# A change to a kernel

A Trainium2 kernel in raw Bass. Each change is traced through the code before it is run; then its result is given, and at the end why.

## The inputs

From the reference program:

~~~python
kernel_name = 'mk_audio_tower_d1_tok_audfeat256_r4_81ca60'
~~~

The reference program's inputs, by name, type and shape:

~~~text
x: float32 [16, 750, 64]
L0_tok_W_in: float32 [2, 64, 64]
L0_tok_b_in: float32 [2, 64]
L0_tok_W_out: float32 [2, 64, 64]
L0_tok_b_out: float32 [2, 64]
L0_tok_core_diag: float32 [64]
L0_tok_conv_filter: float32 [15]
L0_attn_ln_g: float32 [64]
L0_attn_ln_b: float32 [64]
L0_attn_fwd_w_ih: float32 [192, 64]
L0_attn_fwd_w_hh: float32 [192, 64]
L0_attn_fwd_b_ih: float32 [192]
L0_attn_fwd_b_hh: float32 [192]
L0_attn_rev_w_ih: float32 [192, 64]
L0_attn_rev_w_hh: float32 [192, 64]
L0_attn_rev_b_ih: float32 [192]
L0_attn_rev_b_hh: float32 [192]
L0_attn_gate_w: float32 [64, 128]
L0_attn_gate_b: float32 [64]
L0_attn_out_w: float32 [64, 64]
L0_attn_out_b: float32 [64]
L0_ffn_Wq_pk: float32 [64, 512]
L0_ffn_pk_keys: float32 [2, 64, 8, 32]
L0_ffn_Wq: float32 [64, 512]
L0_ffn_keys_table: float32 [32768, 64]
L0_ffn_values_table: float32 [32768, 64]
L0_ffn_Wo: float32 [512, 64]
~~~

## The kernel

This version passes the check below. Parts that the changes do not touch are left out, as marked.

~~~python
from contextlib import ExitStack
import numpy as np
import concourse.bass as bass
from concourse import mybir
ALU = mybir.AluOpType
ACT = mybir.ActivationFunctionType
AX_X = mybir.AxisListType.X
F32 = mybir.dt.float32
U32 = mybir.dt.uint32
B, T_IN, D = 16, 750, 64
TAPS, STRIDE = 15, 2
T = (T_IN - 1) // STRIDE + 1
PAD = TAPS // 2
PAIRS = B // 2
H, K, NK = 8, 16, 64
TT = 125
NT = T // TT
BLK = T_IN // TT
EPS = 1e-5
LOWEST = -3.0e38
HK = H * K
SEGMENTS = []
for _a in range(K):
    _nb = K // (_a + 1)
    if SEGMENTS and SEGMENTS[-1][2] == _nb:
        SEGMENTS[-1][1] += 1
    else:
        SEGMENTS.append([_a, 1, _nb])
CAND = sum(na * nb for _, na, nb in SEGMENTS)
GROUP = 5
NG = TT // GROUP
FIELDS = [
    ("ident", 128), ("mean", 128), ("vecs", 4 + 3 + TAPS + 3), ("gatew", 64), ("diff", 64),
    ("pickrev", 64), ("outw", 64), ("mask8", H), ("iota", CAND), ("causal", T + TT),
    ("headoff", H), ("wq", 512), ("wo", 512),
]
EARLY = [
    ("win0", 128), ("win1", 128), ("wout1", 128), ("wout0", 128), ("wih", 192), ("whh", 192),
    ("bih", 192), ("bhh", 192), ("dirsel", 2 * B), ("wqpkT", 256), ("keys", 1024),
]
WIDTH = sum(w for _, w in FIELDS)
EARLY_WIDTH = sum(w for _, w in EARLY)
V_BTOK, V_CORE, V_LNG, V_LNB, V_FILT = 0, 4, 5, 6, 7
V_GATEB = V_FILT + TAPS
V_OUTB = V_GATEB + 1
V_EPS = V_OUTB + 1
def fields(tensor, names):
    views, at = {}, 0
    for name, width in names:
        views[name] = tensor[:, at:at + width]
        at += width
    return views
def build(nc, x, pack, early, table, out):
    resid = nc.dram_tensor("resid", (B, D, T), F32).ap()
    with ExitStack() as ctx:
        cst = ctx.enter_context(nc.sbuf_tensor("cst", [128, WIDTH], F32))
        hist = ctx.enter_context(nc.sbuf_tensor("hist", [128, T, B], F32))
        keymat = ctx.enter_context(nc.sbuf_tensor("keymat", [64, 1024], F32))
        ps = ctx.enter_context(nc.psum_tensor("ps", [128, 8, 512], F32))
        col = fields(cst, FIELDS)
        with ExitStack() as until_gru:
            def sb(name, shape):
                return until_gru.enter_context(nc.sbuf_tensor(name, shape, F32))
# ... lines 64 to 72 left out
def token_mixer(nc, x, packs, csts, col, core, steps, resid, ps):
    vec = col["vecs"]
    with ExitStack() as ctx:
        def sb(name, shape):
            return ctx.enter_context(nc.sbuf_tensor(name, shape, F32))
        def sem(name):
            return ctx.enter_context(nc.semaphore(name))
# ... lines 80 to 114 left out
        def _(sp):
            for dst, src in zip(csts, packs):
                sp.dma_start(dst[:], src[:]).then_inc(s_cst, 16)
            with sp.Fori(0, PAIRS // 2) as g:
                for u in range(2):
                    sp.wait_ge(s_tr, g * 2 + (u + 1))
                    for half in range(2):
                        src = x[bass.ds(g * 2 + (u + 8 * half), 1)].rearrange("o (p k) d -> p (o k) d", k=BLK)
                        sp.dma_start(xin[u][:, :, half, :], src).then_inc(s_x[u], 16)
        @block.tensor
        def _(pe):
            pe.wait_ge(s_cst, 32)
            nc.tensor.nop().then_inc(s_tr, 2)
            banks = [ps[:, 4 * u:4 * u + 4, :] for u in range(2)]
            def layer(g, u, k, weight, src):
                for j in range(2):
                    mm = nc.tensor.matmul(banks[u][:, 2 + j, 0:T], weight, src[:, j * T:(j + 1) * T],
                                          start=True, stop=True)
                mm.then_inc(s_mm, 1)
            def stat(u, bank, src):
                nc.tensor.matmul(banks[u][:, bank, 0:T], col["mean"], src[:, :],
                                 start=True, stop=True).then_inc(s_stat, 1)
            with pe.Fori(0, PAIRS // 2) as g:
                for u in range(2):
                    pe.wait_ge(s_x[u], g * 32 + 32)
                    pe.wait_ge(s_xn, g * 2 + (u + 1))
                    for k in range(BLK):
                        tr = nc.tensor.transpose(banks[u][:, k // 3, (k % 3) * TT:(k % 3 + 1) * TT],
                                                 xin[u][:, k].rearrange("p a d -> p (a d)"), col["ident"][0:TT, 0:TT])
                    tr.then_inc(s_tr, 1)
                for u in range(2):
                    pe.wait_ge(s_xT, g * 2 + (u + 1))
                    layer(g, u, 0, col["win0"], xT[u])
                for u in range(2):
                    pe.wait_ge(s_th, g * 8 + (u + 1))
                    layer(g, u, 1, col["win1"], one[u])
                for u in range(2):
                    pe.wait_ge(s_sq, g * 2 + (u + 1))
                    layer(g, u, 2, col["wout1"], one[u])
                for u in range(2):
                    pe.wait_ge(s_th, g * 8 + (4 + u + 1))
                    layer(g, u, 3, col["wout0"], two[u])
                for u in range(2):
                    pe.wait_ge(s_nrm, g * 6 + (u + 1))
                    stat(u, 0, hT[u])
                for u in range(2):
                    pe.wait_ge(s_csq, g * 4 + (u + 1))
                    stat(u, 1, sq[u])
                for u in range(2):
                    pe.wait_ge(s_nrm, g * 6 + (2 + u + 1))
                    stat(u, 0, nrm[u])
                for u in range(2):
                    pe.wait_ge(s_csq, g * 4 + (2 + u + 1))
                    stat(u, 1, sq[u])
        @block.scalar
        def _(act):
            act.wait_ge(s_cst, 32)
            nc.scalar.activation(core[:], vec[:, V_CORE:V_CORE + 1], ACT.Abs).then_inc(s_setup, 1)
            act.wait_ge(s_pad, 4)
            with act.Fori(0, PAIRS // 2) as g:
                def tanh(g, u, k, dst):
                    act.wait_ge(s_mm, g * 8 + (2 * k + u + 1))
                    src = ps[:, 4 * u + 2:4 * u + 4, 0:T]
                    nc.scalar.activation(dst.rearrange("p (a b) -> p a b", a=2), src, ACT.Tanh,
                                         bias=vec[:, V_BTOK + k:V_BTOK + k + 1]).then_inc(s_th, 1)
                for u in range(2):
                    tanh(g, u, 0, one[u][:, :])
                for u in range(2):
                    tanh(g, u, 1, two[u][:, :])
                for u in range(2):
                    tanh(g, u, 2, two[u][:, :])
                for u in range(2):
                    act.wait_ge(s_cen, g * 4 + (u + 1))
                    tanh(g, u, 3, padded[u][:, PAD:PAD + T_IN])
                for v in range(2):
                    for u in range(2):
                        act.wait_ge(s_cen, g * 4 + (2 + 2 * v + u + 1))
                        nc.scalar.activation(sq[u][:, :], cen[u][:, :], ACT.Square).then_inc(s_csq, 1)
                    for u in range(2):
                        act.wait_ge(s_stat, g * 8 + (4 * v + 2 + u + 1))
                        nc.scalar.activation(sd[u][:, :], ps[:, 4 * u + 1, 0:T], ACT.Sqrt,
                                             bias=vec[:, V_EPS:V_EPS + 1]).then_inc(s_sd, 1)
                for u in range(2):
                    act.wait_ge(s_xn, g * 2 + (2 + u + 1))
                    nc.scalar.copy(steps[0:64, :, bass.ds(g * 2 + u, 1)], xn[u][0:64, :].unsqueeze(2))
                    nc.scalar.copy(steps[64:128, :, bass.ds(g * 2 + (u + B), 1)], xn[u][0:64, ::-1].unsqueeze(2))
                    nc.scalar.copy(steps[0:64, :, bass.ds(g * 2 + (u + 8), 1)], xn[u][64:128, :].unsqueeze(2)).then_inc(s_put, 1)
        @block.gpsimd
        def _(pool):
            for u in range(2):
                nc.gpsimd.memset(padded[u][:, 0:PAD], 0.0).then_inc(s_pad, 1)
                nc.gpsimd.memset(padded[u][:, PAD + T_IN:], 0.0).then_inc(s_pad, 1)
            with pool.Fori(0, PAIRS // 2) as g:
                for u in range(2):
                    pool.wait_ge(s_xn, g * 2 + (2 + u + 1))
                    nc.gpsimd.tensor_copy(steps[64:128, :, bass.ds(g * 2 + (u + 8 + B), 1)], xn[u][64:128, ::-1].unsqueeze(2)).then_inc(s_put2, 1)
                    for half in range(2):
                        pool.dma_start(resid[bass.ds(g * 2 + (u + 8 * half), 1)].rearrange("o d t -> (o d) t"),
                                       res[u][64 * half:64 * half + 64, :]).then_inc(s_res[u], 16)
                for u in range(2):
                    pool.wait_ge(s_res[u], g * 32 + 32)
                    pool.sem_inc(s_free, 1)
        @block.vector
        def _(dve):
# ... lines 219 to 221 left out
            dve.wait_ge(s_setup, 1)
            nc.vector.nop().then_inc(s_xn, 2)
            nc.vector.nop().then_inc(s_cen, 2)
            nc.vector.nop().then_inc(s_put, 2)
            nc.vector.nop().then_inc(s_put2, 2)
            nc.vector.nop().then_inc(s_free, 2)
            dve.wait_ge(s_pad, 4)
            with dve.Fori(0, PAIRS // 2) as g:
# ... lines 230 to 236 left out
                for u in range(2):
                    dve.wait_ge(s_th, g * 8 + (2 + u + 1))
                    nc.vector.scalar_tensor_tensor(one[u][:, :], two[u][:, :], core[:], two[u][:, :],
                                                   ALU.mult, ALU.mult).then_inc(s_sq, 1)
                for k in range(TAPS):
                    for u in range(2):
# ... lines 243 to 245 left out
                        if k == 0:
                            dve.wait_ge(s_th, g * 8 + (6 + u + 1))
                            nc.vector.tensor_scalar(hT[u][:, :], taps, f, None, ALU.mult).then_inc(done, 1)
                        else:
                            dve.wait_ge(s_dve, g * (2 * TAPS) + (2 * (k - 1) + u + 1))
                            nc.vector.scalar_tensor_tensor(hT[u][:, :], taps, f, hT[u][:, :],
                                                           ALU.mult, ALU.add).then_inc(done, 1)
                for v in range(2):
                    for u in range(2):
# ... lines 255 to 261 left out
                    for u in range(2):
# ... lines 263 to 267 left out
                        nc.vector.tensor_tensor((nrm, xn)[v][u][:, :], cen[u][:, :], sd[u][:, :],
                                                ALU.mult).then_inc(s_nrm, 1)
                    if v == 0:
                        for u in range(2):
# ... lines 272 to 274 left out
                for u in range(2):
                    dve.wait_ge(s_nrm, g * 6 + (4 + u + 1))
                    dve.wait_ge(s_dve, g * (2 * TAPS) + (2 * TAPS - 2 + u + 1))
                    nc.vector.tensor_scalar(xn[u][:, :], xn[u][:, :], vec[:, V_LNG:V_LNG + 1], vec[:, V_LNB:V_LNB + 1],
                                            ALU.mult, ALU.add).then_inc(s_xn, 1)
UNROLL = 22
def gru(nc, col, steps, states, ps):
    N = 2 * B
    with ExitStack() as ctx:
        def sb(name, shape):
            return ctx.enter_context(nc.sbuf_tensor(name, shape, F32))
        def sem(name):
            return ctx.enter_context(nc.semaphore(name))
# ... lines 288 to 303 left out
        part = [ctx.enter_context(nc.sbuf_tensor(f"bias_part{i}", [128, 4, 64], BF16)) for i in range(3)]
        bias = ctx.enter_context(nc.sbuf_tensor("bias", [128, 4, 64], BF16))
        which = ctx.enter_context(nc.sbuf_tensor("which", [128, N], BF16))
        s_b = sem("g_bias_chain")
        BIAS_LINKS = 11
# ... lines 309 to 312 left out
        assert rounds * UNROLL == T - 1 and UNROLL % 2 == 0
        def run(eng, step):
            step(0, 0, True)
            with eng.Fori(0, rounds) as i:
                for j in range(UNROLL):
                    step(i * UNROLL + (j + 1), (j + 1) % 2, False)
        @block.tensor
        def _(pe):
            def step(s, k, first):
                xs = steps[:, bass.ds(s, 1), :].rearrange("p o b -> p (o b)")
                bank = [ps[0:64, 4 * k + q, 0:N] for q in range(4)]
                def add_bias(q):
                    return nc.tensor.matmul(bank[(0, 1, 3, 2)[q]], bias[:, q, :], which[:], start=True,
                                            stop=(first and q == 3))
                def add_input(q, gate, stop):
                    return nc.tensor.matmul(bank[q], wih[gate], xs, start=False, stop=stop)
                add_bias(2)
                add_input(3, 2, True)
                add_bias(0)
                mr = add_input(0, 0, first)
                mn = add_bias(3)
                add_bias(1)
                mz = add_input(1, 1, first)
                if first:
                    mr.then_inc(s_r, 1)
                    mn.then_inc(s_n, 1)
                    mz.then_inc(s_z, 1)
                    return
                pe.wait_ge(s_h, s * 2)
                nc.tensor.matmul(bank[0], whh[0], hmov[:, 1 - k, :], start=False, stop=True).then_inc(s_r, 1)
                nc.tensor.matmul(bank[2], whh[2], hmov[:, 1 - k, :], start=False, stop=True).then_inc(s_n, 1)
                nc.tensor.matmul(bank[1], whh[1], hmov[:, 1 - k, :], start=False, stop=True).then_inc(s_z, 1)
            pe.wait_ge(s_b, BIAS_LINKS)
            run(pe, step)
        @block.scalar
        def _(act):
            def step(s, k, first):
                act.wait_ge(s_r, s + 1)
                nc.scalar.activation(r[:, k, :], ps[0:64, 4 * k, 0:N], ACT.Sigmoid).then_inc(s_rs, 1)
                act.wait_ge(s_z, s + 1)
                nc.scalar.activation(z[:, k, :], ps[0:64, 4 * k + 1, 0:N], ACT.Sigmoid).then_inc(s_zs, 1)
                act.wait_ge(s_pre, s + 1)
                nc.scalar.activation(n[:, k, :], npre[:, k, :], ACT.Tanh).then_inc(s_ns, 1)
            run(act, step)
        @block.vector
        def _(dve):
            count = [0]
            def link(ins):
                count[0] += 1
                ins.then_inc(s_b, 1)
                dve.wait_ge(s_b, count[0])
            bih, bhh = (col[w].rearrange("p (g d) -> p g d", g=3) for w in ("bih", "bhh"))
            nc.vector.tensor_tensor(total[:, 0:2, :], bih[:, 0:2, :], bhh[:, 0:2, :], ALU.add)
            nc.vector.tensor_copy(total[:, 2, :], bih[:, 2, :])
            link(nc.vector.tensor_copy(total[:, 3, :], bhh[:, 2, :]))
            link(nc.vector.tensor_copy(part[0][:], total[:]))
            link(nc.vector.tensor_tensor(left[:], total[:], part[0][:], ALU.subtract))
            link(nc.vector.tensor_copy(part[1][:], left[:]))
            link(nc.vector.tensor_tensor(left[:], left[:], part[1][:], ALU.subtract))
            link(nc.vector.tensor_copy(part[2][:], left[:]))
            link(nc.vector.memset(bias[:], 0.0))
            for i in range(3):
                link(nc.vector.tensor_copy(bias[32 * i:32 * i + 32], part[i][32 * i:32 * i + 32]))
            nc.vector.memset(hmov[:], 0.0)
            link(nc.vector.tensor_copy(which[:], col["dirsel"]))
            assert count[0] == BIAS_LINKS
            def step(s, k, first):
                dve.wait_ge(s_rs, s + 1)
                dve.wait_ge(s_n, s + 1)
                nc.vector.tensor_tensor(rn[:, k, :], ps[0:64, 4 * k + 2, 0:N], r[:, k, :], ALU.mult).then_inc(s_rn, 1)
                dve.wait_ge(s_rn, s + 1)
                nc.vector.tensor_tensor(npre[:, k, :], rn[:, k, :], ps[0:64, 4 * k + 3, 0:N], ALU.add).then_inc(s_pre, 1)
                dve.wait_ge(s_zs, s + 1)
                nc.vector.tensor_scalar(omz[:, k, :], z[:, k, :], -1.0, 1.0, ALU.mult, ALU.add).then_inc(s_omz, 1)
                if first:
                    nc.vector.memset(zh[:, k, :], 0.0).then_inc(s_zh, 1)
                else:
                    dve.wait_ge(s_st, s)
                    nc.vector.tensor_tensor(zh[:, k, :], z[:, k, :], states[:, bass.ds(s - 1, 1), :].rearrange("p o b -> p (o b)"),
                                            ALU.mult).then_inc(s_zh, 1)
                dve.wait_ge(s_omz, s + 1)
                dve.wait_ge(s_ns, s + 1)
                nc.vector.tensor_tensor(m[:, k, :], omz[:, k, :], n[:, k, :], ALU.mult).then_inc(s_m, 1)
                dve.wait_ge(s_zh, s + 1)
                dve.wait_ge(s_m, s + 1)
                nc.vector.tensor_tensor(hmov[0:64, k, 0:B], m[:, k, 0:B], zh[:, k, 0:B], ALU.add).then_inc(s_h, 1)
                nc.vector.tensor_tensor(hmov[64:128, k, B:], m[:, k, B:], zh[:, k, B:], ALU.add).then_inc(s_h, 1)
                nc.vector.tensor_tensor(states[:, bass.ds(s, 1), :].rearrange("p o b -> p (o b)"), m[:, k, :], zh[:, k, :],
                                        ALU.add).then_inc(s_st, 1)
            run(dve, step)
def turn_and_fold(nc, col, states, hist, keymat, ps):
    with nc.semaphore("b_key_product") as s_mm, nc.semaphore("b_copied") as s_cp, nc.Block() as block:
        @block.tensor
        def _(pe):
            for k in range(4):
                last = nc.tensor.matmul(ps[0:64, k, 0:256], col["wqpkT"][:, k * 64:(k + 1) * 64],
                                        col["keys"][:, k * 256:(k + 1) * 256], start=True, stop=True)
            last.then_inc(s_mm, 1)
        @block.scalar
        def _(act):
            nc.scalar.copy(hist[0:64], states[:, :, 0:B]).then_inc(s_cp, 1)
            act.wait_ge(s_mm, 1)
            nc.scalar.copy(keymat[:].rearrange("p (k n) -> p k n", k=4), ps[0:64, 0:4, 0:256]).then_inc(s_cp, 1)
            act.wait_ge(s_cp, 3)
        @block.vector
        def _(dve):
            nc.vector.tensor_copy(hist[64:128], states[:, ::-1, B:]).then_inc(s_cp, 1)
            dve.wait_ge(s_cp, 3)
def attention(nc, cst, keymat, table, out, resid, hist, ps):
    vec = cst["vecs"]
    ident = cst["ident"]
    with ExitStack() as ctx:
        def sb(name, shape, dt=F32):
            return ctx.enter_context(nc.sbuf_tensor(name, shape, dt))
        def sem(name):
            return ctx.enter_context(nc.semaphore(name))
        rows = sb("rows", [128, TT, 2 * D])
        wmat = sb("wmat", [128, TT, H])
        wT = sb("wT", [128, NT, TT])
        idxT = sb("idxT", [128, NT, TT], U32)
        kvT = sb("kvT", [128, H, T])
        vout = sb("vout", [TT, NT, H * D])
        resb = sb("resb", [64, T])
        gate = sb("gate", [64, T])
        mix = sb("mix", [64, T])
        cen = sb("cen", [64, T])
# ... lines 439 to 441 left out
        top = sb("top", [TT, 16, K])
        topi = sb("topi", [TT, 16, K], U32)
        topf = sb("topf", [TT, 16, K])
        cs = sb("cs", [TT, H, CAND])
        ci = sb("ci", [TT, H, CAND])
        fin = sb("fin", [TT, H, K])
# ... lines 448 to 450 left out
        idxf = sb("idxf", [TT, H, K])
        ew = sb("ew", [TT, H, K])
        esum = sb("esum", [TT, H])
# ... lines 454 to 464 left out
        s_chain = sem("c_pre_vector_chain")
        s_cur = sem("c_row_promoted")
        s_fs, s_fsc, s_fk = sem("c_score_product"), sem("c_scores_copied"), sem("c_scores_used")
        s_fd = sem("c_front_vector_chain")
        s_hot = sem("c_one_hot_chain")
        s_few, s_fexp = sem("c_exponents_ready"), sem("c_exponentials")
        s_fi, s_ft, s_fT = sem("c_indices_and_weights"), sem("c_turned"), sem("c_turned_copied")
        s_g = [sem(f"c_gathered{g}") for g in range(NG)]
        s_wm, s_rf, s_ke = sem("c_weight_matrix"), sem("c_row_slots_used"), sem("c_kv_copied")
        s_av, s_avc, s_aq, s_aqc = sem("c_vout_product"), sem("c_vout_copied"), sem("c_q_product"), sem("c_q_copied")
        s_s, s_sm, s_nm, s_e = sem("c_sim"), sem("c_sim_masked"), sem("c_max_negated"), sem("c_exp")
        s_ri, s_dg, s_tp, s_tpc = sem("c_sum_inverted"), sem("c_scaled_identity"), sem("c_probs_turned"), sem("c_probs_copied")
        s_o, s_osb, s_out = sem("c_out_summed"), sem("c_out_copied"), sem("c_out_stored")
        block = ctx.enter_context(nc.Block())
        def nothing(*_):
            pass
        def run(eng, pre, front, turn, weigh, promote, gathered, attend):
            pre(0)
            for c in range(NT):
                front(c, 0, c)
                if c < NT - 1:
                    turn(c, c)
                if c == 0:
                    weigh(0, 0)
            with eng.Fori(0, B - 1) as n:
                promote(n)
                for c in range(NT):
                    gathered(n * NT + c, c)
                    turn(n * NT + (c + NT - 1), (c + NT - 1) % NT)
                    weigh(n * NT + (c + 1), (c + 1) % NT)
                    attend(n * NT + c, n, c, n * NT + (c + NT))
                    if c == 0:
                        pre(n + 1)
                    front(n * NT + (c + NT), n + 1, c)
            promote(B - 1)
            for c in range(NT):
                gathered((B - 1) * NT + c, c)
                if c == 0:
                    turn(B * NT - 1, NT - 1)
                if c < NT - 1:
                    weigh((B - 1) * NT + c + 1, c + 1)
                attend((B - 1) * NT + c, B - 1, c, B * NT)
        def settle(eng):
            eng.sem_inc(s_passed, 1)
        @block.sync
        def _(sp):
            sp.dma_start(resb[:], resid[0]).then_inc(s_rb, 16)
            def stores(n):
                for c in range(NT):
                    sp.wait_ge(s_osb, n * NT + (c + 2))
                    dst = out[bass.ds(n, 1), c * TT:(c + 1) * TT, :] if not isinstance(n, int) else out[n:n + 1, c * TT:(c + 1) * TT, :]
                    sp.dma_start(dst.rearrange("o t d -> (o t) d"), osb[:]).then_inc(s_out, 16)
            with sp.Fori(0, B - 1) as n:
                sp.wait_ge(s_ph, n + 1)
                sp.dma_start(resb[:], resid[bass.ds(n + 1, 1)].rearrange("o d t -> (o d) t")).then_inc(s_rb, 16)
                stores(n)
            stores(B - 1)
            sp.wait_ge(s_out, 16 * (B * NT + 1))
        @block.gpsimd
        def _(pool):
            with pool.Fori(0, B) as n:
                for c in range(NT):
                    pool.wait_ge(s_fT, n * NT + (c + 1))
                    for g in range(NG):
                        pool.wait_ge(s_rf, n * (NT * NG) + (c * NG + g + 1))
                        settle(pool)
                        for t in range(g * GROUP, (g + 1) * GROUP):
                            nc.gpsimd.indirect_dma_start(
                                out=rows[:, t, :], out_offset=None, in_=table[:, :],
                                in_offset=bass.IndirectOffsetOnAxis(ap=idxT[:, c, t:t + 1], axis=0),
                            ).then_inc(s_g[g], 16)
        @block.tensor
        def _(pe):
            def mm(out_, lhsT, rhs, start=True, stop=True):
                return nc.tensor.matmul(out_, lhsT, rhs, start=start, stop=stop)
            nc.tensor.nop().then_inc(s_rf, NG)
            def pre(b):
                hb = hist[:, :, bass.ds(b, 1)] if not isinstance(b, int) else hist[:, :, b:b + 1]
                hb = hb.rearrange("p t o -> p (t o)")
                mm(ps[0:64, 2, 0:T], cst["gatew"], hb)
                mm(ps[0:64, 3, 0:T], cst["diff"], hb)
                mm(ps[0:64, 4, 0:T], cst["pickrev"], hb).then_inc(s_p1, 1)
                pe.wait_ge(s_pt, b + 1)
                settle(pe)
                mm(ps[0:64, 5, 0:T], cst["outw"][0:64], mix[:]).then_inc(s_po, 1)
                pe.wait_ge(s_ph, b + 1)
                settle(pe)
                mm(ps[0:64, 2, 0:T], cst["mean"][0:64, 0:64], pre_h[:]).then_inc(s_pm, 1)
                pe.wait_ge(s_pq, b + 1)
                settle(pe)
                mm(ps[0:64, 3, 0:T], cst["mean"][0:64, 0:64], gate[:]).then_inc(s_pv, 1)
            def front(f, b, c):
                pe.wait_ge(s_pu, b + 1)
                if not (isinstance(f, int) and f == 0):
                    pe.wait_ge(s_fT, f)
                mm(ps[0:TT, 2, :], pre_u[:, c * TT:(c + 1) * TT], keymat[:, 0:512])
                mm(ps[0:TT, 3, :], pre_u[:, c * TT:(c + 1) * TT], keymat[:, 512:1024]).then_inc(s_fs, 1)
            def turn(f, c):
                pe.wait_ge(s_fi, f + 1)
                nc.tensor.transpose(ps[:, 2, 0:TT], idxf[:].rearrange("p h k -> p (h k)"), ident[0:TT, 0:TT])
                nc.tensor.transpose(ps[:, 2, 128:128 + TT], ew[:].rearrange("p h k -> p (h k)"),
                                    ident[0:TT, 0:TT]).then_inc(s_ft, 1)
            def gathered(q, c):
                pe.wait_ge(s_wm, q + 1)
                pe.wait_ge(s_ke, q + 1)
                for g in range(NG):
                    pe.wait_ge(s_g[g], (q + 1) * (16 * GROUP))
                    for t in range(g * GROUP, (g + 1) * GROUP):
                        last = mm(ps[:, t // 64, (t % 64) * H:(t % 64 + 1) * H], rows[:, t, :], wmat[:, t, :])
                    last.then_inc(s_rf, 1)
            def attend(q, n, c, turned):
                pe.wait_ge(s_ke, q + 2)
                for h in range(H):
                    last = mm(ps[0:TT, 6, h * D:(h + 1) * D], kvT[64:128, h, c * TT:(c + 1) * TT],
                              cst["wo"][64:128, h * D:(h + 1) * D])
                last.then_inc(s_av, 1)
                pe.wait_ge(s_cur, n + 1)
                pe.wait_ge(s_fT, turned)
                settle(pe)
                for h in range(H):
                    last = mm(ps[0:64, 2 + h // 4, (h % 4) * TT:(h % 4 + 1) * TT], cst["wq"][0:64, h * D:(h + 1) * D],
                              cur_u[:, c * TT:(c + 1) * TT])
                last.then_inc(s_aq, 1)
                pe.wait_ge(s_aqc, q + 1)
                def sim(h):
                    if h >= 2:
                        pe.wait_ge(s_sm, q * H + (h - 1))
                    mm(ps[0:TT, 4 + h % 2, 0:(c + 1) * TT], qt[:, h, :], kvT[0:64, h, 0:(c + 1) * TT]).then_inc(s_s, 1)
                sim(0)
                for h in range(H):
                    if h + 1 < H:
                        sim(h + 1)
                    pe.wait_ge(s_dg, q * H + (h + 1))
                    if h == 0:
                        pe.wait_ge(s_avc, q + 1)
                    for j in range(c + 1):
                        last = mm(ps[0:TT, 6, j * TT:(j + 1) * TT], prob[:, h % 2, j * TT:(j + 1) * TT], dg[:, h % 2, :])
                    last.then_inc(s_tp, 1)
                    pe.wait_ge(s_tpc, q * H + (h + 1))
                    if h == 0:
                        pe.wait_ge(s_osb, q + 1)
                    for j in range(c + 1):
                        mm(ps[0:TT, 7, 0:D], probT[:, j * TT:(j + 1) * TT], vout[:, j, h * D:(h + 1) * D],
                           start=(h == 0 and j == 0), stop=False)
                mm(ps[0:TT, 7, 0:D], cur_h[:, c * TT:(c + 1) * TT], ident[0:64, 0:D], start=False).then_inc(s_o, 1)
            run(pe, pre, front, turn, nothing, nothing, gathered, attend)
        @block.scalar
        def _(act):
            def pre(b):
                act.wait_ge(s_p1, b + 1)
                nc.scalar.activation(gate[:], ps[0:64, 2, 0:T], ACT.Sigmoid, bias=vec[0:64, V_GATEB:V_GATEB + 1]).then_inc(s_pg, 1)
                act.wait_ge(s_pc, b + 1)
                nc.scalar.activation(gate[:], cen[:], ACT.Square).then_inc(s_pq, 1)
                act.wait_ge(s_pv, b + 1)
                nc.scalar.activation(mix[:], ps[0:64, 3, 0:T], ACT.Sqrt, bias=vec[0:64, V_EPS:V_EPS + 1]).then_inc(s_psd, 1)
            def front(f, b, c):
                act.wait_ge(s_fs, f + 1)
                if not (isinstance(f, int) and f == 0):
                    act.wait_ge(s_fk, f)
                flat = sc[:].rearrange("p g k -> p (g k)")
                nc.scalar.copy(flat[:, 0:512], ps[0:TT, 2, :])
                nc.scalar.copy(flat[:, 512:1024], ps[0:TT, 3, :]).then_inc(s_fsc, 1)
                act.wait_ge(s_few, f + 1)
                nc.scalar.activation(ew[:], ew[:], ACT.Exp).then_inc(s_fexp, 1)
            def promote(n):
                act.wait_ge(s_pu, n + 1)
                act.wait_ge(s_o, n * NT + 1)
                nc.scalar.copy(cur_h[:], pre_h[:])
                nc.scalar.copy(cur_u[:], pre_u[:]).then_inc(s_cur, 1)
            def gathered(q, c):
                act.wait_ge(s_rf, q * NG + 2 * NG)
                dst = kvT[:, :, c * TT:(c + 1) * TT]
                nc.scalar.copy(dst[:, :, 0:64], ps[:, 0, :].rearrange("p (t h) -> p h t", h=H))
                nc.scalar.copy(dst[:, :, 64:TT], ps[:, 1, 0:(TT - 64) * H].rearrange("p (t h) -> p h t", h=H)).then_inc(s_ke, 1)
            def attend(q, n, c, turned):
                act.wait_ge(s_av, q + 1)
                nc.scalar.copy(vout[:, c, :], ps[0:TT, 6, :]).then_inc(s_avc, 1)
                act.wait_ge(s_aq, q + 1)
                for j in range(2):
                    last = nc.scalar.mul(qt[:, 4 * j:4 * j + 4, :], ps[0:64, 2 + j, 0:4 * TT].rearrange("p (h t) -> p h t", h=4), D ** -0.5)
                last.then_inc(s_aqc, 1)
                J = (c + 1) * TT
                for h in range(H):
                    act.wait_ge(s_nm, q * H + (h + 1))
                    if h >= 2:
                        act.wait_ge(s_tp, q * H + (h - 1))
                    nc.scalar.activation(prob[:, h % 2, 0:J], sm[:, h % 2, 0:J], ACT.Exp, bias=mx[:, 1, h:h + 1],
                                         accum_out=mx[:, 2, h:h + 1]).then_inc(s_e, 1)
                    act.wait_ge(s_tp, q * H + (h + 1))
                    nc.scalar.copy(probT[:, 0:J], ps[0:TT, 6, 0:J]).then_inc(s_tpc, 1)
                act.wait_ge(s_o, q + 2)
                act.wait_ge(s_out, q * 16 + 16)
                nc.scalar.copy(osb[:], ps[0:TT, 7, 0:D]).then_inc(s_osb, 1)
            run(act, pre, front, nothing, nothing, promote, gathered, attend)
        @block.vector
        def _(dve):
            nc.vector.nop().then_inc(s_ke, 1)
            nc.vector.nop().then_inc(s_osb, 1)
            nc.vector.nop().then_inc(s_o, 1)
            nc.vector.nop().then_inc(s_out, 16)
            def pre(b):
                dve.wait_ge(s_pg, b + 1)
                nc.vector.tensor_tensor(mix[:], gate[:], ps[0:64, 3, 0:T], ALU.mult).then_inc(s_chain, 1)
                dve.wait_ge(s_chain, b * 3 + 1)
                nc.vector.tensor_tensor(mix[:], mix[:], ps[0:64, 4, 0:T], ALU.add).then_inc(s_pt, 1)
                dve.wait_ge(s_po, b + 1)
                dve.wait_ge(s_rb, b * 16 + 16)
                if not (isinstance(b, int) and b == 0):
                    dve.wait_ge(s_cur, b)
                nc.vector.scalar_tensor_tensor(pre_h[:], ps[0:64, 5, 0:T], vec[0:64, V_OUTB:V_OUTB + 1], resb[:],
                                               ALU.add, ALU.add).then_inc(s_ph, 1)
                dve.wait_ge(s_ph, b + 1)
                dve.wait_ge(s_pm, b + 1)
                nc.vector.tensor_tensor(cen[:], pre_h[:], ps[0:64, 2, 0:T], ALU.subtract).then_inc(s_pc, 1)
                dve.wait_ge(s_psd, b + 1)
                nc.vector.reciprocal(mix[:], mix[:]).then_inc(s_chain, 1)
                dve.wait_ge(s_pc, b + 1)
                dve.wait_ge(s_chain, b * 3 + 2)
                nc.vector.tensor_tensor(pre_u[:], cen[:], mix[:], ALU.mult).then_inc(s_pu, 1)
                nc.vector.nop().then_inc(s_chain, 1)
            LINKS = 18
            def front(f, b, c):
                count = [0]
                def link(ins):
                    count[0] += 1
                    ins.then_inc(s_fd, 1)
                    dve.wait_ge(s_fd, f * LINKS + count[0])
                def top16(values, best, where, groups):
                    settle(dve)
                    for g in range(groups):
                        last = nc.vector.max(best[:, g, 0:8], values[:, g, :])
                    link(last)
                    settle(dve)
                    for g in range(groups):
# ... lines 699 to 709 left out
                    return last
                dve.wait_ge(s_fsc, f + 1)
                top16(sc, top, topi, 16).then_inc(s_fk, 1)
                dve.wait_ge(s_fk, f + 1)
# ... lines 714 to 733 left out
                link(top16(cs, fin, posi, H))
                nc.vector.tensor_tensor(ew[:], fin[:], fin[:, :, 0:1].broadcast_to([TT, H, K]), ALU.subtract).then_inc(s_few, 1)
                link(nc.vector.tensor_copy(posf[:], posi[:]))
                for h in range(0, H, 2):
                    nc.vector.tensor_tensor(hot[:], posf[:, h:h + 2, :].unsqueeze(3).broadcast_to([TT, 2, K, CAND]),
                                            cst["iota"][0:TT].unsqueeze(1).unsqueeze(1).broadcast_to([TT, 2, K, CAND]),
                                            ALU.is_equal).then_inc(s_hot, 1)
                    dve.wait_ge(s_hot, f * 12 + (3 * (h // 2) + 1))
                    nc.vector.tensor_tensor(hot[:], hot[:], ci[:, h:h + 2, :].unsqueeze(2).broadcast_to([TT, 2, K, CAND]),
                                            ALU.mult).then_inc(s_hot, 1)
                    dve.wait_ge(s_hot, f * 12 + (3 * (h // 2) + 2))
                    nc.vector.tensor_reduce(idxf[:, h:h + 2, :], hot[:], AX_X, ALU.add).then_inc(s_hot, 1)
                    dve.wait_ge(s_hot, f * 12 + (3 * (h // 2) + 3))
                dve.wait_ge(s_fexp, f + 1)
                link(nc.vector.tensor_reduce(esum[:], ew[:], AX_X, ALU.add))
                link(nc.vector.reciprocal(esum[:], esum[:]))
                nc.vector.tensor_tensor(ew[:], ew[:], esum[:].unsqueeze(2).broadcast_to([TT, H, K]), ALU.mult).then_inc(s_fi, 1)
                while count[0] < LINKS:
                    count[0] += 1
                    nc.vector.nop().then_inc(s_fd, 1)
            def turn(f, c):
                dve.wait_ge(s_ft, f + 1)
                if not (isinstance(f, int) and f < NT):
                    dve.wait_ge(s_rf, f * NG - (NT - 2) * NG)
                nc.vector.tensor_copy(idxT[:, c, :], ps[:, 2, 0:TT])
                nc.vector.tensor_copy(wT[:, c, :], ps[:, 2, 128:128 + TT]).then_inc(s_fT, 1)
            def weigh(q, c):
                dve.wait_ge(s_rf, q * NG + NG)
                dve.wait_ge(s_fT, q + 1)
                nc.vector.tensor_tensor(wmat[:], wT[:, c, :].unsqueeze(2).broadcast_to([128, TT, H]),
                                        cst["mask8"].unsqueeze(1).broadcast_to([128, TT, H]), ALU.mult).then_inc(s_wm, 1)
            def attend(q, n, c, turned):
                J = (c + 1) * TT
                mask = cst["causal"][0:TT, T - c * TT:T + TT]
                def scaled_identity(h):
                    dve.wait_ge(s_e, q * H + (h + 1))
                    nc.vector.reciprocal(mx[:, 3, h:h + 1], mx[:, 2, h:h + 1]).then_inc(s_ri, 1)
                    dve.wait_ge(s_ri, q * H + (h + 1))
                    if h >= 2:
                        dve.wait_ge(s_tp, q * H + (h - 1))
                    nc.vector.tensor_scalar(dg[:, h % 2, :], ident[0:TT, 0:TT], mx[:, 3, h:h + 1], None,
                                            ALU.mult).then_inc(s_dg, 1)
                for h in range(H):
                    dve.wait_ge(s_s, q * H + (h + 1))
                    if h >= 2:
                        dve.wait_ge(s_e, q * H + (h - 1))
                    settle(dve)
                    nc.vector.tensor_tensor_reduce(sm[:, h % 2, 0:J], ps[0:TT, 4 + h % 2, 0:J], mask, 1.0, LOWEST,
                                                   ALU.add, ALU.max, mx[:, 0, h:h + 1]).then_inc(s_sm, 1)
                    dve.wait_ge(s_sm, q * H + (h + 1))
                    nc.vector.tensor_scalar(mx[:, 1, h:h + 1], mx[:, 0, h:h + 1], -1.0, None, ALU.mult).then_inc(s_nm, 1)
                    if h >= 1:
                        scaled_identity(h - 1)
                scaled_identity(H - 1)
            run(dve, pre, front, turn, weigh, nothing, nothing, attend)
def kernel(**inputs):
    from concourse.bacc import Bacc
    from concourse.bass_utils import run_bass_kernel_spmd
    pack, early = pack_constants(inputs)
    table = np.concatenate([inputs["L0_ffn_keys_table"], inputs["L0_ffn_values_table"]], axis=1)
    arrays = {"x_dram": np.ascontiguousarray(inputs["x"]), "pack_dram": pack, "early_dram": early,
              "table_dram": np.ascontiguousarray(table)}
    nc = Bacc("TRN2", target_bir_lowering=False, num_devices=1)
    args = [nc.dram_tensor(name, a.shape, mybir.dt.from_np(a.dtype), kind="ExternalInput").ap()
            for name, a in arrays.items()]
    result = nc.dram_tensor("out_dram", (B, T, D), F32, kind="ExternalOutput").ap()
    build(nc, *args, result)
    r = run_bass_kernel_spmd(nc, [arrays], core_ids=[0])
    return r.results[0]["out_dram"]
def pack_constants(inputs):
    w = {k[3:]: np.asarray(v) for k, v in inputs.items() if k != "x"}
    def two(a, b):
        z = np.zeros((128, 128), np.float32)
        z[0:64, 0:64], z[64:, 64:] = a, b
        return z
    def low(a):
        z = np.zeros((128, a.shape[1]), np.float32)
        z[0:a.shape[0]] = a
        return z
    def both(v):
        return np.concatenate([v, v])[:, None]
# ... lines 815 to 830 left out
    for side in ("ih", "hh"):
        f["w" + side] = np.concatenate([w[f"attn_fwd_w_{side}"].T, w[f"attn_rev_w_{side}"].T])
        rows = np.zeros((128, 192), np.float32)
        for i in (0, 32, 64):
            rows[i], rows[i + 1] = w[f"attn_fwd_b_{side}"], w[f"attn_rev_b_{side}"]
        f["b" + side] = rows
    f["gatew"] = w["attn_gate_w"].T
    eye = np.eye(64, dtype=np.float32)
    f["diff"] = np.concatenate([eye, -eye])
    f["pickrev"] = np.concatenate([0 * eye, eye])
    f["outw"] = low(w["attn_out_w"].T)
    f["mask8"] = np.repeat(np.eye(H, dtype=np.float32), K, axis=0)
    f["iota"] = np.broadcast_to(np.arange(CAND, dtype=np.float32), (128, CAND))
    tri = np.where(np.arange(128)[:, None] >= np.arange(TT)[None], 0.0, LOWEST).astype(np.float32)
    f["causal"] = np.concatenate([np.zeros((128, T), np.float32), tri], axis=1)
    f["headoff"] = np.broadcast_to(np.arange(H, dtype=np.float32) * NK * NK, (128, H))
    qpk = w["ffn_Wq_pk"].T.reshape(4, 128, 64)
    f["wqpkT"] = np.concatenate(list(qpk), axis=1)
    keys = np.zeros((2, 2, 4, 32, 4, 64), np.float32)
    for h in range(4):
        keys[:, :, h, :, h, :] = w["ffn_pk_keys"].reshape(2, 64, 2, 4, 32)[:, :, :, h].transpose(0, 2, 3, 1)
    f["keys"] = np.concatenate(list(keys.reshape(4, 128, 256)), axis=1)
    f["wq"] = low(w["ffn_Wq"])
    wo = np.zeros((128, 512), np.float32)
    wo[64:] = w["ffn_Wo"].reshape(8, 64, 64).transpose(1, 0, 2).reshape(64, 512)
    f["wo"] = wo
# ... lines 857 to 860 left out
~~~

## The check

Each version is built for the chip and then run in the instruction-level simulator with its race detector on. The run must end, and the outputs must be finite and agree with the reference within bounds. A version can fail by a data race, a semaphore race, a deadlock, NaN or inf, wrong values, a read of memory that it has not written, or a refusal by the build. The simulator fills memory that was never written with NaN and refuses most reads of bytes that still belong to an earlier tile.

## Change 1, to the kernel above

~~~diff
--- before.py
+++ after.py
@@ -27,11 +27,9 @@
     else:
         SEGMENTS.append([_a, 1, _nb])
 CAND = sum(na * nb for _, na, nb in SEGMENTS)
-GROUP = 5
-NG = TT // GROUP
 FIELDS = [
     ("ident", 128), ("mean", 128), ("vecs", 4 + 3 + TAPS + 3), ("gatew", 64), ("diff", 64),
-    ("pickrev", 64), ("outw", 64), ("mask8", H), ("iota", CAND), ("causal", T + TT),
+    ("pickrev", 64), ("outw", 64), ("iota", CAND), ("causal", T + TT),
     ("headoff", H), ("wq", 512), ("wo", 512),
 ]
 EARLY = [
@@ -426,10 +424,9 @@
             return ctx.enter_context(nc.sbuf_tensor(name, shape, dt))
         def sem(name):
             return ctx.enter_context(nc.semaphore(name))
-        rows = sb("rows", [128, TT, 2 * D])
-        wmat = sb("wmat", [128, TT, H])
-        wT = sb("wT", [128, NT, TT])
-        idxT = sb("idxT", [128, NT, TT], U32)
+        rows = sb("rows", [TT, HK, 2 * D])
+        wtok = sb("wtok", [TT, NT, HK])
+        idx = sb("idx", [TT, NT, HK], U32)
         kvT = sb("kvT", [128, H, T])
         vout = sb("vout", [TT, NT, H * D])
         resb = sb("resb", [64, T])
@@ -468,9 +465,9 @@
         s_fd = sem("c_front_vector_chain")
         s_hot = sem("c_one_hot_chain")
         s_few, s_fexp = sem("c_exponents_ready"), sem("c_exponentials")
-        s_fi, s_ft, s_fT = sem("c_indices_and_weights"), sem("c_turned"), sem("c_turned_copied")
-        s_g = [sem(f"c_gathered{g}") for g in range(NG)]
-        s_wm, s_rf, s_ke = sem("c_weight_matrix"), sem("c_row_slots_used"), sem("c_kv_copied")
+        s_fi = sem("c_indices_and_weights")
+        s_g = [sem(f"c_gathered{h}") for h in range(H)]
+        s_wm, s_rf, s_ke = sem("c_rows_weighted"), sem("c_row_slots_used"), sem("c_kv_copied")
         s_av, s_avc, s_aq, s_aqc = sem("c_vout_product"), sem("c_vout_copied"), sem("c_q_product"), sem("c_q_copied")
         s_s, s_sm, s_nm, s_e = sem("c_sim"), sem("c_sim_masked"), sem("c_max_negated"), sem("c_exp")
         s_ri, s_dg, s_tp, s_tpc = sem("c_sum_inverted"), sem("c_scaled_identity"), sem("c_probs_turned"), sem("c_probs_copied")
@@ -478,32 +475,22 @@
         block = ctx.enter_context(nc.Block())
         def nothing(*_):
             pass
-        def run(eng, pre, front, turn, weigh, promote, gathered, attend):
+        def run(eng, pre, front, promote, gathered, attend):
             pre(0)
             for c in range(NT):
                 front(c, 0, c)
-                if c < NT - 1:
-                    turn(c, c)
-                if c == 0:
-                    weigh(0, 0)
             with eng.Fori(0, B - 1) as n:
                 promote(n)
                 for c in range(NT):
                     gathered(n * NT + c, c)
-                    turn(n * NT + (c + NT - 1), (c + NT - 1) % NT)
-                    weigh(n * NT + (c + 1), (c + 1) % NT)
-                    attend(n * NT + c, n, c, n * NT + (c + NT))
+                    attend(n * NT + c, n, c)
                     if c == 0:
                         pre(n + 1)
                     front(n * NT + (c + NT), n + 1, c)
             promote(B - 1)
             for c in range(NT):
                 gathered((B - 1) * NT + c, c)
-                if c == 0:
-                    turn(B * NT - 1, NT - 1)
-                if c < NT - 1:
-                    weigh((B - 1) * NT + c + 1, c + 1)
-                attend((B - 1) * NT + c, B - 1, c, B * NT)
+                attend((B - 1) * NT + c, B - 1, c)
         def settle(eng):
             eng.sem_inc(s_passed, 1)
         @block.sync
@@ -524,20 +511,20 @@
         def _(pool):
             with pool.Fori(0, B) as n:
                 for c in range(NT):
-                    pool.wait_ge(s_fT, n * NT + (c + 1))
-                    for g in range(NG):
-                        pool.wait_ge(s_rf, n * (NT * NG) + (c * NG + g + 1))
+                    pool.wait_ge(s_fi, n * NT + (c + 1))
+                    for h in range(H):
+                        pool.wait_ge(s_rf, n * (NT * H) + (c * H + h + 1))
                         settle(pool)
-                        for t in range(g * GROUP, (g + 1) * GROUP):
+                        for k in range(h * K, (h + 1) * K):
                             nc.gpsimd.indirect_dma_start(
-                                out=rows[:, t, :], out_offset=None, in_=table[:, :],
-                                in_offset=bass.IndirectOffsetOnAxis(ap=idxT[:, c, t:t + 1], axis=0),
-                            ).then_inc(s_g[g], 16)
+                                out=rows[:, k, :], out_offset=None, in_=table[:, :],
+                                in_offset=bass.IndirectOffsetOnAxis(ap=idx[:, c, k:k + 1], axis=0),
+                            ).then_inc(s_g[h], 16)
         @block.tensor
         def _(pe):
             def mm(out_, lhsT, rhs, start=True, stop=True):
                 return nc.tensor.matmul(out_, lhsT, rhs, start=start, stop=stop)
-            nc.tensor.nop().then_inc(s_rf, NG)
+            nc.tensor.nop().then_inc(s_rf, H)
             def pre(b):
                 hb = hist[:, :, bass.ds(b, 1)] if not isinstance(b, int) else hist[:, :, b:b + 1]
                 hb = hb.rearrange("p t o -> p (t o)")
@@ -556,30 +543,25 @@
             def front(f, b, c):
                 pe.wait_ge(s_pu, b + 1)
                 if not (isinstance(f, int) and f == 0):
-                    pe.wait_ge(s_fT, f)
+                    pe.wait_ge(s_fsc, f)
                 mm(ps[0:TT, 2, :], pre_u[:, c * TT:(c + 1) * TT], keymat[:, 0:512])
                 mm(ps[0:TT, 3, :], pre_u[:, c * TT:(c + 1) * TT], keymat[:, 512:1024]).then_inc(s_fs, 1)
-            def turn(f, c):
-                pe.wait_ge(s_fi, f + 1)
-                nc.tensor.transpose(ps[:, 2, 0:TT], idxf[:].rearrange("p h k -> p (h k)"), ident[0:TT, 0:TT])
-                nc.tensor.transpose(ps[:, 2, 128:128 + TT], ew[:].rearrange("p h k -> p (h k)"),
-                                    ident[0:TT, 0:TT]).then_inc(s_ft, 1)
             def gathered(q, c):
-                pe.wait_ge(s_wm, q + 1)
                 pe.wait_ge(s_ke, q + 1)
-                for g in range(NG):
-                    pe.wait_ge(s_g[g], (q + 1) * (16 * GROUP))
-                    for t in range(g * GROUP, (g + 1) * GROUP):
-                        last = mm(ps[:, t // 64, (t % 64) * H:(t % 64 + 1) * H], rows[:, t, :], wmat[:, t, :])
+                for h in range(H):
+                    pe.wait_ge(s_wm, q * H + (h + 1))
+                    for k in range(K):
+                        last = mm(ps[:, h // 4, (h % 4) * TT:(h % 4 + 1) * TT], rows[:, h * K + k, :],
+                                  ident[0:TT, 0:TT], start=(k == 0), stop=(k == K - 1))
                     last.then_inc(s_rf, 1)
-            def attend(q, n, c, turned):
+            def attend(q, n, c):
                 pe.wait_ge(s_ke, q + 2)
                 for h in range(H):
                     last = mm(ps[0:TT, 6, h * D:(h + 1) * D], kvT[64:128, h, c * TT:(c + 1) * TT],
                               cst["wo"][64:128, h * D:(h + 1) * D])
                 last.then_inc(s_av, 1)
                 pe.wait_ge(s_cur, n + 1)
-                pe.wait_ge(s_fT, turned)
+                pe.wait_ge(s_fsc, min(q + NT, B * NT) if isinstance(q, int) else q + NT)
                 settle(pe)
                 for h in range(H):
                     last = mm(ps[0:64, 2 + h // 4, (h % 4) * TT:(h % 4 + 1) * TT], cst["wq"][0:64, h * D:(h + 1) * D],
@@ -607,7 +589,7 @@
                         mm(ps[0:TT, 7, 0:D], probT[:, j * TT:(j + 1) * TT], vout[:, j, h * D:(h + 1) * D],
                            start=(h == 0 and j == 0), stop=False)
                 mm(ps[0:TT, 7, 0:D], cur_h[:, c * TT:(c + 1) * TT], ident[0:64, 0:D], start=False).then_inc(s_o, 1)
-            run(pe, pre, front, turn, nothing, nothing, gathered, attend)
+            run(pe, pre, front, nothing, gathered, attend)
         @block.scalar
         def _(act):
             def pre(b):
@@ -632,11 +614,11 @@
                 nc.scalar.copy(cur_h[:], pre_h[:])
                 nc.scalar.copy(cur_u[:], pre_u[:]).then_inc(s_cur, 1)
             def gathered(q, c):
-                act.wait_ge(s_rf, q * NG + 2 * NG)
+                act.wait_ge(s_rf, q * H + 2 * H)
                 dst = kvT[:, :, c * TT:(c + 1) * TT]
-                nc.scalar.copy(dst[:, :, 0:64], ps[:, 0, :].rearrange("p (t h) -> p h t", h=H))
-                nc.scalar.copy(dst[:, :, 64:TT], ps[:, 1, 0:(TT - 64) * H].rearrange("p (t h) -> p h t", h=H)).then_inc(s_ke, 1)
-            def attend(q, n, c, turned):
+                nc.scalar.copy(dst[:, 0:4, :], ps[:, 0, 0:4 * TT].rearrange("p (h t) -> p h t", h=4))
+                nc.scalar.copy(dst[:, 4:8, :], ps[:, 1, 0:4 * TT].rearrange("p (h t) -> p h t", h=4)).then_inc(s_ke, 1)
+            def attend(q, n, c):
                 act.wait_ge(s_av, q + 1)
                 nc.scalar.copy(vout[:, c, :], ps[0:TT, 6, :]).then_inc(s_avc, 1)
                 act.wait_ge(s_aq, q + 1)
@@ -655,7 +637,7 @@
                 act.wait_ge(s_o, q + 2)
                 act.wait_ge(s_out, q * 16 + 16)
                 nc.scalar.copy(osb[:], ps[0:TT, 7, 0:D]).then_inc(s_osb, 1)
-            run(act, pre, front, nothing, nothing, promote, gathered, attend)
+            run(act, pre, front, promote, gathered, attend)
         @block.vector
         def _(dve):
             nc.vector.nop().then_inc(s_ke, 1)
@@ -682,7 +664,7 @@
                 dve.wait_ge(s_chain, b * 3 + 2)
                 nc.vector.tensor_tensor(pre_u[:], cen[:], mix[:], ALU.mult).then_inc(s_pu, 1)
                 nc.vector.nop().then_inc(s_chain, 1)
-            LINKS = 18
+            LINKS = 19
             def front(f, b, c):
                 count = [0]
                 def link(ins):
@@ -744,25 +726,23 @@
                     dve.wait_ge(s_hot, f * 12 + (3 * (h // 2) + 2))
                     nc.vector.tensor_reduce(idxf[:, h:h + 2, :], hot[:], AX_X, ALU.add).then_inc(s_hot, 1)
                     dve.wait_ge(s_hot, f * 12 + (3 * (h // 2) + 3))
+                link(nc.vector.tensor_copy(idx[:, c, :], idxf[:].rearrange("p h k -> p (h k)")))
                 dve.wait_ge(s_fexp, f + 1)
                 link(nc.vector.tensor_reduce(esum[:], ew[:], AX_X, ALU.add))
                 link(nc.vector.reciprocal(esum[:], esum[:]))
-                nc.vector.tensor_tensor(ew[:], ew[:], esum[:].unsqueeze(2).broadcast_to([TT, H, K]), ALU.mult).then_inc(s_fi, 1)
+                nc.vector.tensor_tensor(wtok[:, c, :].rearrange("p (h k) -> p h k", k=K), ew[:],
+                                        esum[:].unsqueeze(2).broadcast_to([TT, H, K]), ALU.mult).then_inc(s_fi, 1)
                 while count[0] < LINKS:
                     count[0] += 1
                     nc.vector.nop().then_inc(s_fd, 1)
-            def turn(f, c):
-                dve.wait_ge(s_ft, f + 1)
-                if not (isinstance(f, int) and f < NT):
-                    dve.wait_ge(s_rf, f * NG - (NT - 2) * NG)
-                nc.vector.tensor_copy(idxT[:, c, :], ps[:, 2, 0:TT])
-                nc.vector.tensor_copy(wT[:, c, :], ps[:, 2, 128:128 + TT]).then_inc(s_fT, 1)
-            def weigh(q, c):
-                dve.wait_ge(s_rf, q * NG + NG)
-                dve.wait_ge(s_fT, q + 1)
-                nc.vector.tensor_tensor(wmat[:], wT[:, c, :].unsqueeze(2).broadcast_to([128, TT, H]),
-                                        cst["mask8"].unsqueeze(1).broadcast_to([128, TT, H]), ALU.mult).then_inc(s_wm, 1)
-            def attend(q, n, c, turned):
+            def gathered(q, c):
+                dve.wait_ge(s_fi, q + 1)
+                for h in range(H):
+                    dve.wait_ge(s_g[h], (q + 1) * (16 * K))
+                    group = rows[:, h * K:(h + 1) * K, :]
+                    nc.vector.tensor_tensor(group, group, wtok[:, c, h * K:(h + 1) * K].unsqueeze(2).broadcast_to([TT, K, 2 * D]),
+                                            ALU.mult).then_inc(s_wm, 1)
+            def attend(q, n, c):
                 J = (c + 1) * TT
                 mask = cst["causal"][0:TT, T - c * TT:T + TT]
                 def scaled_identity(h):
@@ -785,7 +765,7 @@
                     if h >= 1:
                         scaled_identity(h - 1)
                 scaled_identity(H - 1)
-            run(dve, pre, front, turn, weigh, nothing, nothing, attend)
+            run(dve, pre, front, nothing, gathered, attend)
 def kernel(**inputs):
     from concourse.bacc import Bacc
     from concourse.bass_utils import run_bass_kernel_spmd
@@ -839,7 +819,6 @@
     f["diff"] = np.concatenate([eye, -eye])
     f["pickrev"] = np.concatenate([0 * eye, eye])
     f["outw"] = low(w["attn_out_w"].T)
-    f["mask8"] = np.repeat(np.eye(H, dtype=np.float32), K, axis=0)
     f["iota"] = np.broadcast_to(np.arange(CAND, dtype=np.float32), (128, CAND))
     tri = np.where(np.arange(128)[:, None] >= np.arange(TT)[None], 0.0, LOWEST).astype(np.float32)
     f["causal"] = np.concatenate([np.zeros((128, T), np.float32), tri], axis=1)
~~~

### Trace

1. Hunks in order.
 - Constants: `GROUP`, `NG` and field `mask8` go.
 - SBUF: `rows` becomes [125,128,128]; `wmat`, `wT`, `idxT` are replaced by `wtok` [125,3,128] and `idx` [125,3,128] U32.
 - Semaphores: `s_ft`, `s_fT` go; `s_g` has 8 members; `s_wm` counts 8 per chunk.
 - `run`: `turn` and `weigh` go, `attend` loses an argument.
 - Pool: waits on `s_fi` and `s_rf`, gathers 16 slots per head.
 - PE: the nop adds 8; `front` and `attend` wait on `s_fsc`; `gathered` accumulates in banks 0 and 1.
 - ACT: `gathered` waits q*8+16 and copies head-major.
 - DVE: `LINKS` 19, a copy into `idx`, product into `wtok`, a new in-place `gathered`.
 - Packing: `mask8` goes.

2. Names and space. NT is 3 (T=375). `rows` grows from 64000 to 65536 bytes per partition, `wtok` and `idx` grow 36 bytes each, and `wmat` frees 4000, so usage shrinks. The three `run` calls each pass six arguments matching `(eng, pre, front, promote, gathered, attend)`. No printed line still uses `turned`, `NG`, `s_fT` or `mask8`. The omitted parts of pack_constants and front are unseen.

3. Does the arithmetic keep its meaning? Before, head h and token t received the sum over k of weight times row through `wmat`. Now `group * wtok[...]` scales row (t, h*16+k), and `mm(..., rows[:, h*K+k, :], ident[0:TT,0:TT])` gives out[d,t] = scaled row[t,k,d], summed over 16 values of k. lhsT is [125,128], rhs [125,125], out [128,125]. The shapes agree, and d stays on partitions with keys at 0..63 and values at 64..127. Flattening `p h k -> p (h k)` gives h*16+k in both `idx` and `wtok`. Token t sits on partition t for both, since `idxf` and `ew` are [TT,H,K].

4. PSUM groups. Columns are (h%4)*125, ending at 500 of 512, in banks h//4 = 0 and 1. `start=(k == 0)` at h=1 clears bits over all of bank 0, where h=0 has data. Is head 0 harmed? The PSUM page of the Trainium skill says only bits are cleared, not data. Head 0 has issued all 16 matmuls, and matmuls complete in order, so nothing accumulates there again. Within head 1, k=0 overwrites and k=1..15 add. All 128 output partitions are written, so no partial quadrant matters. The sums survive.

5. Evacuation. ACT at q=0 waits `s_rf` 16 = 8 from the nop + 8 groups; at q=1, 24; at q=47, 392 = 8+384. The sources `ps[:, 0, 0:500]` and `ps[:, 1, 0:500]` become [128,4,125], equal to `dst[:, 0:4, :]` and `dst[:, 4:8, :]`. PE at q waits `s_ke` q+1; the DVE nop gives the first 1, ACT's q-1 copy the next. The final copy's increment covers the first copy, as ACT is strict FIFO and both precede it. PE therefore does not write banks 0 or 1 under ACT's read.

6. Gather slots. Pool for q=0 waits `s_rf` 1..8, met by the nop. For q=1, h=0 it waits 9, which is PE's group 0 of q=0; for q=47, h=7 it waits 384. Rewriting rows of head h follows PE's last read of that head, and PE waited `s_wm` q*8+h+1, so it follows DVE's in-place write too. `s_g[h]` gets 16 DMAs * 16 = 256 per chunk; DVE waits (q+1)*256. Could a DMA of q+1 fill a missing count of q? It is issued only after `s_rf`, which needs `s_wm`, which needs the whole 256 of q. No. The last wait is 12288, against 3840 before, so a small doubt remains there.

7. `idx` lifetime. Fronts 0,1,2 write slots 0,1,2. Pool waits `s_fi` q+1, incremented by the `wtok` product, and the `idx` copy was waited for earlier by `link`. Front q+3 rewrites slot c. DVE order in the loop is `gathered(q)`, `attend(q)`, then `front(q+3)`. `gathered(q)` waits for all eight `s_g` at full count, so every DMA reading slot c has landed. At q=0: all 128 DMAs are done before front 3 writes slot 0. The reuse is ordered. The operand is a [125,1] U32 offset AP and the output is 125 by 128 fp32; the DMA page allows partition counts that are not multiples of 16.

8. DVE read-after-write. `idxf` is reduced under `s_hot` and waited for before `link(tensor_copy(idx...))`. `esum` is linked twice, and `ew` comes from ACT under `s_fexp`. `wtok` for q is read after `dve.wait_ge(s_fi, q + 1)`. The in-place product reads and writes the same elements through the same pattern, with both inputs starting at partition 0, so the quadrant hang on the VectorE page is not formed. `tensor_tensor` has no 2-port mode that would split the pattern.

9. With PE's turning removed, who protects `idxf` and `ew`? Their readers are now DVE only (besides ACT's Exp, fenced by `s_few` and `s_fexp`). The next front's writes to them come after links and waits, well behind the product incrementing `s_fi`, on a strict FIFO engine. `wtok[:, c]` is rewritten by front q+3, after the eight products of `gathered(q)` and the whole of `attend(q)`, whose first score waits for PE's chain through `s_ke`, `s_rf` and `s_wm`.

10. Banks 2 and 3. Front f writes them after `s_fsc` f, meaning ACT copied the scores of f-1. On PE, attend q comes after fronts 0..q+2, and waits `s_fsc` q+3. At q=0 this is 3; at q=44 it is 47; at q=45, 46, 47 `min` gives 48, the total. No wait overshoots. `attend` then waits `s_aqc` q+1, so ACT's q copy ends before PE's pre or front writes banks 2 and 3. After pre, front waits `s_pu` b+1, and `pre_u` comes after ACT's Sqrt read bank 3 and DVE's subtract read bank 2. DVE no longer reads bank 2 for turning. Every reader is covered.

11. `pre_u` and `pre_h`. Does dropping turn let DVE rewrite `pre_u` under PE's front? DVE's own front f waited `s_fsc` f+1, hence `s_fs` f+1, before going to pre(n+1). `promote` reads them and DVE waits `s_cur`. This closes.

12. Links. One `link` is added and `LINKS` is 19. The old count was at most 18, since a greater count would have run past the per-front base; the loop pads to 19. The left-out top16 is unchanged.

13. Deadlock by hand. Prologue: all do pre(0) and fronts 0..2. Front 1 on PE waits `s_fsc` 1, from ACT; ACT's front 1 waits `s_fk` 1 from DVE's front 0. Pool starts at `s_fi` 1. In trip n: Pool gathers q, DVE scales, PE sums, ACT copies, then attend. Pool for q+1 needs only `s_rf` of q and `s_fi` q+2, already supplied by an earlier front. Tail: 45..47 need no further front, and `s_fi` reached 48. No cycle appears.

14. Weighing. Removed waits (`s_fT`, `s_ft`) protected bank 2, `idxf`, `ew`, `idxT` and `wT`; each has a replacement or no longer has a cross-engine reader. The riskiest new access is front q+3 rewriting `idx[:, c, :]` while gathers read it; `dve.wait_ge(s_g[h], (q + 1) * (16 * K))` closes it. The remaining risk is the larger count of `s_g` and unseen lines. The forecast is a pass.

Verdict before the run: it passes the check (chance of passing: 88 in 100).

### Result

The version passed the check. It also gave the right result on a Trainium2 chip.

## Why change 1 passed

A near version deadlocked:

~~~text
DeadlockException: Deadlock detected!
simulate(): machine quiescent with 13 timeline(s) still parked — deadlock:
  The program has branches, so an instruction said to be still to come may never run.
  Core 0: PE is stuck at I-4465 (EventSemaphore, just before kernel.py:526): c_scores_copied (Sem155) is 48 and must be >= 49. Everything found on this core that adds to it has run; ACT I-5071 (TensorCopy, kernel.py:608) is the last in program order.
  Core 0: ACT is stuck at I-5135 (Activation, kernel.py:626): c_q_product (Sem175) is 46 and must be >= 47. PE I-4473 (Matmult, kernel.py:526) would add 1, but comes 8 instructions after I-4465, where PE is stuck; 1 more instruction would add to it.
[cut]
~~~

From that version to this one:

~~~diff
--- before.py
+++ after.py
@@ -30,5 +30,5 @@
 FIELDS = [
     ("ident", 128), ("mean", 128), ("vecs", 4 + 3 + TAPS + 3), ("gatew", 64), ("diff", 64),
-    ("pickrev", 64), ("outw", 64), ("mask8", H), ("iota", CAND), ("causal", T + TT),
+    ("pickrev", 64), ("outw", 64), ("iota", CAND), ("causal", T + TT),
     ("headoff", H), ("wq", 512), ("wo", 512),
 ]
@@ -562,5 +562,5 @@
                 last.then_inc(s_av, 1)
                 pe.wait_ge(s_cur, n + 1)
-                pe.wait_ge(s_fsc, q + NT)
+                pe.wait_ge(s_fsc, min(q + NT, B * NT) if isinstance(q, int) else q + NT)
                 settle(pe)
                 for h in range(H):
@@ -820,5 +820,4 @@
     f["pickrev"] = np.concatenate([0 * eye, eye])
     f["outw"] = low(w["attn_out_w"].T)
-    f["mask8"] = np.repeat(np.eye(H, dtype=np.float32), K, axis=0)
     f["iota"] = np.broadcast_to(np.arange(CAND, dtype=np.float32), (128, CAND))
     tri = np.where(np.arange(128)[:, None] >= np.arange(TT)[None], 0.0, LOWEST).astype(np.float32)
~~~

The easiest break was the tail of PE's `attend`. Fronts run B*NT = 48 times, so `s_fsc` reaches 48 and stops. In the loop q is at most 44, and `q + NT` asks for at most 47. After the loop q is the int 45, 46 or 47, and `q + NT` would be 48, 49 and 50. `min(q + NT, B * NT) if isinstance(q, int) else q + NT` holds all three at 48. The earlier kernel had the same bound: its tail passed `B * NT` as `turned` for the `s_fT` wait.

The near version wrote `pe.wait_ge(s_fsc, q + NT)`. Its message has PE parked with c_scores_copied at 48, needing 49, which is q=46. ACT waits for c_q_product 47, which is `act.wait_ge(s_aq, q + 1)` at q=46; PE's Matmult that would add it comes after the stuck wait. Only the `min` line bears on this; the other two hunks drop the unused `mask8`.

The rule comes from the code and the message: a wait may not ask for more than the total that is ever added.

The other real risk is the reuse of `idx` and `rows`. `dve.wait_ge(s_g[h], (q + 1) * (16 * K))` asks for the full count of each head's gathers before that slot is rewritten, as the DMA page requires.

The trace in hindsight. Step 10 decided it: it ran the `s_fsc` wait at q=0, 44 and 45 to 47 and found 48 as the ceiling, exactly where the near version stopped.

One wording there is false: "attend q comes after fronts 0..q+2". For q=46 and 47 the last front is 47, not 48 or 49. That is why the bound is needed, and the step's own `min` count makes up for it.

Step 14 ranked the `idx` rewrite as riskiest and did not name this wait.

Step 12 rested on left-out lines: the old count of at most 18 was inferred from the passing kernel. The result settles that `LINKS = 19` works, and that an `s_g` target of 12288 works in the simulator and in the chip run.

To carry over. When a wait in an unrolled tail is moved to another semaphore with a target such as `q + NT`, compute the target for every tail trip and compare it with the total number of increments that the producer ever makes.
